# A change to a kernel

A Trainium2 kernel in raw Bass for eight cores. Each change is traced through the code before it is run; then its result is given, and at the end why.

## The inputs

From the reference program:

~~~python
kernel_name = 'mk_vit_tower_postln_d1_tok_img256_r4_b70ae5'
~~~

The reference program's inputs, by name, type and shape, before any split over the cores:

~~~text
x: float32 [128, 64, 64, 3]
L0_tok_fc0_w: float32 [3, 32]
L0_tok_fc0_b: float32 [32]
L0_tok_sw0: float32 [32, 32, 20, 20]
L0_tok_cw0: float32 [32, 32]
L0_tok_cb0: float32 [32]
L0_tok_sw1: float32 [32, 32, 20, 20]
L0_tok_cw1: float32 [32, 32]
L0_tok_cb1: float32 [32]
L0_tok_sw2: float32 [32, 32, 20, 20]
L0_tok_cw2: float32 [32, 32]
L0_tok_cb2: float32 [32]
L0_tok_sw3: float32 [32, 32, 20, 20]
L0_tok_cw3: float32 [32, 32]
L0_tok_cb3: float32 [32]
L0_tok_fc1_w: float32 [32, 64]
L0_tok_fc1_b: float32 [64]
L0_tok_fc2_w: float32 [64, 1]
L0_tok_fc2_b: float32 [1]
L0_attn_Wk: float32 [64, 64]
L0_attn_Wv: float32 [64, 64]
L0_attn_Wr: float32 [64, 64]
L0_attn_Wo: float32 [64, 64]
L0_attn_Wk_ffn: float32 [64, 256]
L0_attn_Wv_ffn: float32 [256, 64]
L0_attn_Wr_ffn: float32 [64, 64]
L0_attn_g1: float32 [64]
L0_attn_b1: float32 [64]
L0_attn_g2: float32 [64]
L0_attn_b2: float32 [64]
L0_attn_spatial_decay: float32 [64]
L0_attn_spatial_first: float32 [64]
L0_ffn_W1: float32 [64, 256]
L0_ffn_b1: float32 [256]
L0_ffn_Wg: float32 [256, 8]
L0_ffn_bg: float32 [8]
L0_ffn_Wd: float32 [8, 256, 64]
L0_ffn_bd: float32 [8, 64]
~~~

## The kernel

This version passes the check below. Parts that the changes do not touch are left out, as marked.

~~~python
from contextlib import ExitStack
import numpy as np
import concourse.bass as bass
from concourse import mybir
F32 = mybir.dt.float32
ALU = mybir.AluOpType
ACT = mybir.ActivationFunctionType
AX = mybir.AxisListType
B, HW, CH, MODES, LAYERS = 128, 64, 32, 20, 4
G = 16
CORES = B // G
PAIRS, QUADS = G // 2, G // 4
J = 4
OCTS = PAIRS // J
OCT = 2 * HW * HW
KR = 2 * MODES
HID, E = 256, 8
T64, CT = HW, HW
TOK, TILES = G * HW // 2, G * HW // 128
TAIL_W = (("ident", 128), ("wk", 128), ("wv", 128), ("wr", 128), ("wo", 128), ("wr_f", 128), ("wk_f", 2 * HID), ("w1", 2 * HID),
          ("wv_f", 2 * CT), ("wg", 2 * E), ("wd", 2 * E * CT), ("b1m", 2), ("bd", TOK), ("bg", TILES * E), ("rank", TILES * E),
          ("g1", 1), ("b1", 1), ("g2", 1), ("b2", 1), ("decay", 1), ("first", 1), ("eps", 1))
TAIL_WORDS = sum(words for name, words in TAIL_W)
NEG = -1e38
FC2_COLS = 15 + 32
FC = 128 + FC2_COLS
W_MODES = list(range(0, MODES, 2)) + list(range(1, MODES, 2))
def dft_tables():
    k, n = np.arange(MODES), np.arange(HW)
    ang = 2 * np.pi * np.outer(n, k) / HW
    cos, sin = np.cos(ang) / 8, np.sin(ang) / 8
    over_w = np.zeros((J, HW // 2, 2, 2, MODES // 2, 2, 2))
    over_h = np.zeros((2, HW, 2, 2, MODES))
    back_h = np.zeros((128, 2, 2, 4, 8))
    back_w = np.zeros((128, 2, HW))
    twice = np.where(k == 0, 1.0, 2.0)[:, None]
    for i in range(2):
        over_h[i, :, 0, 0], over_h[i, :, 0, 1] = cos, -sin
        over_h[i, :, 1, 0], over_h[i, :, 1, 1] = sin, cos
        rows = back_h[64 * i:64 * i + KR].reshape(4, 2, 5, 2, 2, 4, 8)
        c6, s6 = (a.T.reshape(4, 5, 4, 2, 8).transpose(0, 1, 3, 2, 4) for a in (cos, sin))
        rows[:, 0, :, :, 0], rows[:, 1, :, :, 0] = c6, -s6
        rows[:, 0, :, :, 1], rows[:, 1, :, :, 1] = s6, c6
        back_w[64 * i:64 * i + MODES, i], back_w[64 * i + 32:64 * i + 32 + MODES, i] = (twice * cos.T)[W_MODES], (-twice * sin.T)[W_MODES]
    for i in range(J):
        for odd in range(2):
            over_w[i, :, odd, 0, :, i // 2, i % 2], over_w[i, :, odd, 1, :, i // 2, i % 2] = cos[:32, odd::2], -sin[:32, odd::2]
    return {"t_over_w": over_w.reshape(128, J * KR), "t_over_h": over_h.reshape(128, 2 * KR),
            "t_back_h": back_h.reshape(128, 128),
            "t_back_w": back_w.reshape(128, 128),
            "t_quads": np.repeat(np.eye(4), CH, axis=0), "t_ones": (np.arange(128) % CH == 24).astype(float).reshape(128, 1)}
def build(nc, t, out):
    with ExitStack() as ctx:
        def sem(name):
            return ctx.enter_context(nc.semaphore(name))
        MODE_WORDS = CH // 2 * KR * G + 2 * 5 * MODES * CH
        fc0_w = ctx.enter_context(nc.sbuf_tensor("fc0_parts", [128, 256], F32))[:, :]
        WORDS = 53208 - 256 - MODE_WORDS
        arena = ctx.enter_context(nc.sbuf_tensor("arena", [128, WORDS], F32))
        with nc.sbuf_tensor("modes", [128, MODE_WORDS], F32) as modes:
            pass
        parts = ctx.enter_context(nc.sbuf_tensor("parts", [128, MODE_WORDS], F32))
        ps = ctx.enter_context(nc.psum_tensor("ps", [128, 8, 512], F32))
        top = [0]
        def take(n):
            top[0] += n
            assert top[0] <= WORDS, top
            return arena[:, top[0] - n:top[0]]
        over_w, over_h, back_h, back_w = take(J * KR), take(2 * KR), take(128), take(128)
        cwb = take(129)
        cw, cb = cwb[:, 0:128], cwb[:, 128:129]
        biases = take(3)
        fc0_b, fc1_b, fc2_b = (biases[:, i:i + 1] for i in range(3))
        x = take(OCTS * OCT)
        TW = 4096
        T = [take(TW), take(TW)]
        gel = [modes[:, 1024 * i:1024 * i + 1024] for i in range(8)] + [T[0][:, 1024 * (i % 4):1024 * (i % 4) + 1024] for i in range(24)]
        XT = take(4096)
        Xt = [XT[:, 1024 * i:1024 * i + 1024] for i in range(4)] + [T[0][:, 1024 * i:1024 * i + 1024] for i in range(2)]
        Z = arena[:, top[0] - 8192:top[0]]
        Y = modes[:, 0:CH // 2 * KR * G]
        VW = MODES * CH
        V = [T[0][:, VW * g:VW * g + VW] for g in range(5)] + [Y[:, 8192 + VW * g:8192 + VW * g + VW] for g in range(3)]
        ZS = [Y[:, 0:8192], Z]
        SW = 5 * 8 * CH
        stage = take(SW)
        SF = 5 * MODES * CH
        S = modes[:, MODE_WORDS - 2 * SF:MODE_WORDS - SF]
        W = [take(8 * 128) for a in range(5)] + [T[1][:, a * 1024:(a + 1) * 1024] for a in range(4)] + [T[0][:, 2560:3584]]
        W_ALL = arena[:, top[0] - 5 * 1024:top[0]]
# ... lines 91 to 94 left out
        XQ = MODE_WORDS - SF
# ... lines 96 to 100 left out
        SLOTS = 4
# ... lines 102 to 105 left out
        NCONST = 4
# ... lines 107 to 115 left out
        staged, w_spread, a_spread = [sem(f"staged{i}") for i in range(3)], sem("w_spread"), sem("a_spread")
        mix_ps, s_sb = sem("mix_ps"), sem("s_sb")
        v_loaded, v_first = [sem(f"v_loaded{i}") for i in range(PAIRS)], sem("v_first")
        z_ps, z_dve, o_ps = sem("z_ps"), sem("z_dve"), sem("o_ps")
# ... lines 120 to 132 left out
        def bank(i):
            return ps[:, i, :]
        Y_RING, F2_PAIRS, S_RING, Z_PAIRS = (4, 5, 6, 7), (0, 2), (4, 5, 6, 7), (4, 6)
        OUT_PAIRS, LAST_PAIRS = (0, 2) * 5 + (4, 6, 0, 2, 4, 6), (0, 2) * 8
        HID_RING, EX_RING, TP_BANKS = (0, 1, 2, 4), (3, 5, 6), ((0, 7), (6, 0), (6, 0))
        WARM_FIRST = 10
        WARM = (3, 1, 11, 3, 1, 4, 1, 1)
        FC_ORDER = tuple(range(0, 16, 2)) + tuple(range(1, 16, 2)) + tuple(range(16, 32))
        FC1_PAIRS, FC2_BANK = (4, 6) * 4 + (4, 6, 2) * 8, 0
        def fc_block(n):
            return G * (n % 2) + n // 2
        def r(ap):
            return ap.bitcast(mybir.dt.float32r)
        def out_pair(l, n):
            return (LAST_PAIRS if l == LAYERS - 1 else OUT_PAIRS)[n]
        def bank8(i):
            return ps[:, i, :].rearrange("p (h w) -> p h w", h=8)
        def load_x(eng):
            for s in range(SLOTS):
                src = t["x"][s // 2, :, 2048 * (s % 2):2048 * (s % 2) + 2048].rearrange("p (q f) -> q p f", q=4)
                eng.dma_start(xq[:, 512 * s:512 * s + 512], src).then_inc(xin_loaded[s], 16)
        def x0_half(s, i, half):
            h0 = 32 * (s % 2) + 16 * half
            return x[:, s // 2 * OCT:(s // 2 + 1) * OCT].rearrange("p (h i w) -> p i h w", h=HW, i=2)[:, i, h0:h0 + 16, :]
        def x0_psum(g, half):
            b = X0_BANKS[g] + 2 * half
            return ps[:, b:b + 2, :].rearrange("p b (h w) -> p (b h) w", w=HW)
        def xcols(c, i):
            o, k = divmod(c, 8)
            return x[:, o * OCT:(o + 1) * OCT].rearrange("p (h i w) -> p i h w", h=HW, i=2)[:, i, 8 * k:8 * k + 8, :]
        ACT_SPREADS = {7: 4, 12: 6}
        POOL_SPREADS = {n: i + 1 for i, n in enumerate(n for n in range(15) if n not in ACT_SPREADS)}
        def x_rows(l, u, hh):
            return (l - 1) * 32 + 24 + 16 * (u // 2) + 8 * (hh + 1)
        FOLDS = [(u, hh) for u in range(2) for hh in range(2)] + [(u, hh) for hh in range(2) for u in (2, 3)]
        TURNS = (0, 1, 2, 3, 4, 6, 5, 7)
        DVE_FOLDS = (12, 13)
        def half_sums(eng, ops, l, q, done):
            e, odd = l * 16 + q, q % 2
            u, hh = FOLDS[q // 2]
            if q >= 6:
                eng.wait_ge(t_sb, l * 16 + 2 * TURNS.index((q - 6) // 2) + q % 2 + 1)
            else:
                eng.wait_ge(t_sb, l * 16)
            eng.wait_ge(x_ready, x_rows(l, u, hh))
            src = x[:, u // 2 * OCT:(u // 2 + 1) * OCT].rearrange(
                "p (h i v w) -> p i v h w", h=HW, i=2, v=2)[:, u % 2, :, 32 * hh:32 * hh + 32, :]
            ops.tensor_tensor(halves[e % 6].rearrange("p (h w) -> p h w", w=32), src[:, 0], src[:, 1],
                              ALU.subtract if odd else ALU.add).then_inc(done, 1)
        def spread(n, by_act=False):
            tt, a = divmod(n, 5)
            Q = 4 if tt < 2 else 2
# ... lines 185 to 194 left out
        def s_part(s, tt, a):
            return s[:, a * 640:a * 640 + 640].rearrange("p (o y) -> p o y", o=CH)[:, :, 8 * tt:min(8 * tt + 8, MODES)]
        def z_pair(n):
            return Z_PAIRS[n % 2]
        def z_turn(n):
            g, oh = divmod(n, 2)
            j0 = 4 * (g // 2 % 2) + g % 2
            dst = ZS[g // 4].rearrange("p (h j o e) -> p j o h e", h=16, j=8, e=2)
            return dst[:, j0:j0 + 3:2, 16 * oh:16 * oh + 16], ps[:, z_pair(n):z_pair(n) + 2, :]
        def load_v(eng, g, c0=0, c1=VW, loaded=None):
            for kk in range(2):
                p0 = 4 * (g // 2) + 2 * kk + g % 2
                src = S[p0:p0 + 113:16, :].rearrange("p (a f) -> p a f", a=5)[:, :, c0:c1]
                eng.dma_start(V[g][64 * kk:64 * kk + KR, c0:c1], src).then_inc(loaded or v_loaded[g], 16)
        tail_w = W_ALL[:, 0:TAIL_WORDS]
        c0, cut = 0, {}
# ... lines 211 to 214 left out
        (dev, hT, decay_t, v_sb, r_sb, top_now, carry_e, new_e, past_e, now_e,
         past_p, now_v, den, x1, hx, r2_sb, vf_sb, moe, res) = bufs[:19]
        kk, hid = x[:, 19 * TOK:23 * TOK], x[:, 23 * TOK:27 * TOK]
        o_all, q_all, p_all = (x[:, 27 * TOK + (TOK + 8) * i:27 * TOK + (TOK + 8) * i + TOK + 1] for i in range(3))
        hid_hi, hid_lo, wd_hi, wd_lo = (parts[:, i:i + n] for i, n in ((0, 2048), (2048, 2048), (4096, 1024), (5120, 1024)))
        PROD, POOL_SUMS = (E + 1) * CT, TILES - 2
        ACT_PRODUCTS = (3, 6)
# ... lines 222 to 228 left out
        def starts(ap):
            return ap.rearrange("p (q t) -> p q t", t=T64)[:, :, 0:1]
        def by_row(ap):
            return ap.rearrange("p (m h) -> p h m", h=4)
        def by_tile(ap):
            return ap.rearrange("p (h m) -> p h m", h=4)
        def part(ap, h):
            return ap[:, 128 * h:128 * h + 128]
        def products(n):
            acts = len([m for m in ACT_PRODUCTS if m <= n])
            return (prod_act, acts) if n in ACT_PRODUCTS else (prod_sb, n + 1 - acts)
        def gated_tile(n):
            return 2 * (n % 4) + n // 4
        def tail_tensor(pe):
            mm = nc.tensor.matmul
            def keep_warm(n):
                for _ in range(n):
                    mm(bank(3), cut["ident"], cut["wd"][:, 0:TOK], start=True, stop=True)
            def turn(i, src):
                for h in range(4):
                    pe.wait_ge(ln_in, 2 * i + h // 2 + 1)
                    ins = nc.tensor.transpose(part(bank(TP_BANKS[i][h // 2]), h % 2), part(src, h), cut["ident"])
                    if h % 2:
                        ins.then_inc(tp_ps, 1)
            def hidden(w, filled):
                for i in range(2):
                    for m in range(2):
                        c = HID * i + 128 * m
                        mm(bank(HID_RING[2 * i + m]), cut[w][:, c:c + 128], hT, start=True, stop=True).then_inc(filled, 1)
            pe.wait_ge(tail_loaded, 16)
            keep_warm(WARM[0])
            turn(0, dev)
            keep_warm(WARM[1])
            pe.wait_ge(hT_sb, 2)
            for b, w in ((1, "wk"), (2, "wv"), (4, "wr")):
                mm(bank(b), cut[w], hT, start=True, stop=True).then_inc(kvr_ps, 1)
            keep_warm(WARM[2])
            pe.wait_ge(y_in, 1)
            for h in range(4):
                mm(part(bank(5), h), by_row(past_p)[:, h], cut["wo"], start=True, stop=True).then_inc(wo_ps, 1)
            keep_warm(WARM[3])
            turn(1, dev)
            keep_warm(WARM[4])
            pe.wait_ge(hT_sb, 4)
            hidden("wk_f", kf_ps)
            for h in range(4):
                mm(part(bank(7), h), part(hT, h), cut["wr_f"], start=True, stop=True).then_inc(r2_ps, 1)
            for i in range(2):
                pe.wait_ge(kk_sb, 2 * i + 2)
                for h in range(4):
                    for m in range(2):
                        c = 64 * (2 * h + i)
                        f = TOK * (2 * i + m)
                        ins = mm(bank(5)[:, c:c + 64], part(kk[:, f:f + TOK], h), cut["wv_f"][:, 64 * m:64 * m + 64],
                                 start=m == 0, stop=m == 1)
            ins.then_inc(vf_ps, 1)
            keep_warm(WARM[5])
            turn(2, dev)
            keep_warm(WARM[6])
            pe.wait_ge(hT_sb, 6)
            hidden("w1", w1_ps)
            keep_warm(WARM[7])
            for i in range(2):
                pe.wait_ge(hid_sb, 2 * i + 2)
                for h in range(4):
                    for m in range(2):
                        k, f = 2 * h + i, TOK * (2 * i + m)
                        ins = mm(bank(7)[:, E * k:E * k + E], part(hid[:, f:f + TOK], h), cut["wg"][:, E * m:E * m + E],
                                 start=m == 0, stop=m == 1)
            ins.then_inc(lg_ps, 1)
            pe.wait_ge(wd_split, 4)
            for n in range(TILES):
# ... lines 301 to 305 left out
                for m in range(2):
                    f, w = TOK * (2 * i + m), slice(TOK * m, TOK * m + TOK)
                    hi, lo = (r(part(a[:, f:f + TOK], h)) for a in (hid_hi, hid_lo))
                    mm(o, hi, r(wd_hi[:, w]), start=m == 0, stop=False)
                    mm(o, hi, r(wd_lo[:, w]), start=False, stop=False)
                    ins = mm(o, lo, r(wd_hi[:, w]), start=False, stop=m == 1)
                ins.then_inc(ex_ps, 1)
                if n == 1:
                    pe.wait_ge(gates_in, 1)
                    nc.tensor.transpose(bank(0)[0:64, 0:128], gate, cut["ident"]).then_inc(gT_ps, 1)
                    mm(bank(1), cut["ident"], dev, start=True, stop=False)
                    pe.wait_ge(gT_sb, 1)
                    mm(bank(1), gT[0:64, :], cut["bd"][0:64, :], start=False, stop=True).then_inc(bd_ps, 1)
        def tail_scalar(act):
            tables = [0]
            def table(f):
                nc.scalar.activation(spare[:, tables[0]:tables[0] + 1], cut["eps"], f)
                tables[0] += 1
            def norm(i):
                act.wait_ge(var_in, i + 1)
                nc.scalar.activation(rstd, mv.rearrange("p (k s) -> p k s", s=2)[:, :, 1], ACT.Sqrt,
                                     bias=cut["eps"]).then_inc(std_in, 1)
            def turned(i, dst, gain=1.0, bias=0.0):
                for k in range(2):
                    act.wait_ge(tp_ps, 2 * i + k + 1)
                    src = bank(TP_BANKS[i][k])[:, 0:256].rearrange("p (h m) -> p h m", h=2)
                    nc.scalar.activation(dst[:, 2 * k:2 * k + 2], src, ACT.Identity, scale=gain, bias=bias).then_inc(hT_sb, 1)
# ... lines 333 to 350 left out
            for f in range(4):
                act.wait_ge(kf_ps, f + 1)
                nc.scalar.activation(kk[:, TOK * f:TOK * f + TOK], bank(HID_RING[f]), ACT.Relu).then_inc(relu_sb, 1)
            act.wait_ge(r2_ps, 4)
            nc.scalar.activation(r2_sb, bank(7), ACT.Sigmoid).then_inc(sig_sb, 1)
# ... lines 356 to 379 left out
        def tail_gpsimd(pool):
            pool.wait_ge(tail_loaded, 16)
            pool.wait_ge(ht_sb, 1)
            for m in range(2):
                w = slice(TOK * m, TOK * m + TOK)
                nc.gpsimd.tensor_tensor(r(wd_hi[:, w]), cut["wd"][:, w], zero.to_broadcast([128, TOK]),
                                        ALU.add).then_inc(wd_split, 1)
# ... lines 387 to 408 left out
        def tail_vector(dve):
            steps, norms = [0], [0]
            def step(ins):
                steps[0] += 1
                ins.then_inc(dve_step, 1)
                dve.wait_ge(dve_step, steps[0])
            tt, stt = nc.vector.tensor_tensor, nc.vector.scalar_tensor_tensor
            reduce = nc.vector.tensor_reduce
            def tile(ap, k):
                return ap[:, CT * k:CT * k + CT]
            def moments(src, k):
                return nc.vector.bn_stats(bn[:, 6 * k:6 * k + 6], tile(src, k))
            def aggregate(k):
                return nc.vector.bn_aggr(mv[:, 2 * k:2 * k + 2], bn[:, 6 * k:6 * k + 6])
            def tiles(ap):
                return ap.rearrange("p (k c) -> p k c", c=CT)
            def normalise(src, dst, done):
                norms[0] += 1
                dve.wait_ge(var_in, norms[0])
                means = mv.rearrange("p (k s) -> p k s", s=2)[:, :, 0:1]
                tt(tiles(dst), tiles(src), means.to_broadcast([128, TILES, CT]), ALU.subtract).then_inc(centred, 1)
                dve.wait_ge(std_in, norms[0])
                step(nc.vector.reciprocal(rstd, rstd))
                dve.wait_ge(centred, norms[0])
                for i in range(2):
                    half, k = dst[:, TOK // 2 * i:TOK // 2 * (i + 1)], slice(TILES // 2 * i, TILES // 2 * (i + 1))
                    scale = rstd[:, k].rearrange("p (k o) -> p k o", o=1).to_broadcast([128, TILES // 2, CT])
                    tt(tiles(half), tiles(half), scale, ALU.mult).then_inc(done, 1)
            def layer_norm(src, dst, done):
                for k in range(TILES):
                    ins = moments(src, k)
                step(ins)
                for k in range(TILES):
                    ins = aggregate(k)
                ins.then_inc(var_in, 1)
                normalise(src, dst, done)
# ... lines 445 to 482 left out
            for f in range(4):
                dve.wait_ge(relu_sb, f + 1)
                k = kk[:, TOK * f:TOK * f + TOK]
                tt(k, k, k, ALU.mult).then_inc(kk_sb, 1)
            dve.wait_ge(vf_ps, 1)
# ... lines 488 to 492 left out
            for f in range(4):
                c = slice(TOK * f, TOK * f + TOK)
                dve.wait_ge(hid_sb, f + 1)
                step(nc.vector.tensor_copy(r(hid_hi[:, c]), hid[:, c]))
                tt(r(hid_lo[:, c]), hid[:, c], hid_hi[:, c], ALU.subtract).then_inc(hid_lo_sb, 1)
            def te(ap):
                return ap.rearrange("p (k e) -> p k e", e=E)
            def over_e(ap):
                return ap.rearrange("p (k o) -> p k o", o=1).to_broadcast([128, TILES, E])
# ... lines 502 to 514 left out
            def product(n):
                k = gated_tile(n)
                dve.wait_ge(ex_ps, n + 1)
                tt(prod[k][:, CT:PROD].rearrange("p (e c) -> p e c", e=E), bank(EX_RING[n % 3]).rearrange("p (e c) -> p e c", e=E),
                   gate[:, E * k:E * k + E].rearrange("p (e o) -> p e o", o=1).to_broadcast([128, E, CT]),
                   ALU.mult).then_inc(prod_sb, 1)
            def expert_sum(n):
                k = gated_tile(n)
                dve.wait_ge(bd_sb, 1)
                if n < POOL_SUMS:
                    dve.wait_ge(summed, n + 1)
                else:
                    dve.wait_ge(*products(n))
                m = 1 + (E // 2 if n < POOL_SUMS else E)
                step(reduce(tile(moe, k), prod[k][:, 0:CT * m].rearrange("p (e c) -> p c e", e=m), AX.X, ALU.add))
                step(moments(moe, k))
                return aggregate(k)
            product(0)
            dve.wait_ge(gT_ps, 1)
            nc.vector.tensor_copy(gT[0:64, :], bank(0)[0:64, 0:128]).then_inc(gT_sb, 1)
            product(1)
            for n in range(2, TILES):
                if n not in ACT_PRODUCTS:
                    product(n)
                expert_sum(n - 2)
            expert_sum(TILES - 2)
            expert_sum(TILES - 1).then_inc(var_in, 1)
            normalise(moe, res, out_ready)
        @block.gpsimd
        def _(pool):
            pool.dma_start(biases, t["fc_b"]).then_inc(biases_loaded, 16)
            pool.dma_start(quads, t["t_quads"]).then_inc(quads_loaded, 16)
            nc.gpsimd.memset(zero, 0.0).then_inc(gated, 1)
            pool.wait_ge(gated, 1)
            def fold(l, quarters):
                for q in quarters:
                    half_sums(pool, nc.gpsimd, l, q, halves_sb)
            pool.wait_ge(quads_loaded, 16)
            pool.wait_ge(staged[0], 16)
            for n in range(5):
                spread(n)
            for l in range(LAYERS):
                pool.wait_ge(staged[1], l * 16 + 16)
                pool.wait_ge(y_ps, l * 32 + 32)
                for n in (5, 6, 8, 9):
                    spread(n)
                pool.wait_ge(staged[2], l * 16 + 16)
                for n in (10, 11, 13, 14):
                    pool.wait_ge(mix_ps, l * 15 + n - 9)
                    spread(n)
                if l + 1 < LAYERS:
                    pool.wait_ge(staged[0], l * 16 + 32)
                    for n in range(5):
                        spread(n)
                    pool.wait_ge(v_first, 32 * (l + 1))
                    for g in range(PAIRS):
                        pool.wait_ge(v_loaded[g], 32 * (l + 1))
                    fold(l + 1, [q for q in range(16) if q not in DVE_FOLDS])
            tail_gpsimd(pool)
        @block.sync
        def _(sp):
            load_x(sp)
            for dst, name in ((over_w, "t_over_w"), (over_h, "t_over_h"),
                              (back_h, "t_back_h"), (back_w, "t_back_w")):
                sp.dma_start(dst, t[name]).then_inc(consts, 16)
            sp.dma_start(stage, t["sw"][0, 0:128]).then_inc(staged[0], 16)
            sp.wait_ge(w_spread, 5)
            sp.dma_start(stage, t["sw"][0, 128:256]).then_inc(staged[1], 16)
            for l in range(LAYERS):
                if l:
                    sp.wait_ge(x_ready, l * 32 + 24)
                sp.dma_start(cwb, t["cwb"][l]).then_inc(layer_w, 16)
                sp.wait_ge(w_spread, l * 13 + 9)
                sp.wait_ge(a_spread, l * 6 + 4)
                sp.dma_start(stage[0:64, :], t["sw"][l, 256:320]).then_inc(staged[2], 16)
                sp.wait_ge(s_sb, l * 15 + 15)
                load_v(sp, 0, 0, VW // 2, v_first)
                load_v(sp, 0, VW // 2, VW)
                for g in range(2, PAIRS):
                    load_v(sp, g)
                sp.wait_ge(w_spread, l * 13 + 13)
                if l + 1 < LAYERS:
                    sp.wait_ge(a_spread, l * 6 + 6)
                    sp.dma_start(stage, t["sw"][l + 1, 0:128]).then_inc(staged[0], 16)
                    sp.wait_ge(w_spread, l * 13 + 18)
                    sp.dma_start(stage, t["sw"][l + 1, 128:256]).then_inc(staged[1], 16)
            sp.wait_ge(mix_ps, LAYERS * 15)
            sp.dma_start(tail_w, t["tail_w"]).then_inc(tail_loaded, 16)
            sp.wait_ge(v_first, 32 * LAYERS)
            for g in range(PAIRS):
                sp.wait_ge(v_loaded[g], 32 * LAYERS)
            sp.dma_start(fc_raw, t["fc_w"]).then_inc(fc_loaded, 16)
            for i in range(2):
                sp.dma_start(fc2_w[1][64 * i:64 * i + 64, :], t["fc_w"][64 - 64 * i:128 - 64 * i, 128:FC]).then_inc(fc_loaded, 16)
            for i in range(2):
                c = slice(TOK // 2 * i, TOK // 2 * (i + 1))
                sp.wait_ge(out_ready, i + 1)
                sp.dma_start(out[:, c], res[:, c]).then_inc(stored, 16)
            sp.wait_ge(stored, 32)
        @block.tensor
        def _(pe):
            mm = nc.tensor.matmul
            pe.wait_ge(idle_ready, 1)
            for n in range(WARM_FIRST):
                mm(bank(1), idle[:, 0:128], idle, start=True, stop=True)
            pe.wait_ge(fc0_negated, 1)
            def fold0(g):
                s, i = FOLD0[g]
                pe.wait_ge(xq_ready, s + 1)
                for odd in range(2):
                    for v in range(2):
                        for q in range(4):
                            rows = slice(32 * q, 32 * q + 32)
                            o = bank(FOLD0_BANKS[g] + q)[:, 256 * odd:256 * odd + 256].rearrange("p (h w) -> p h w", w=32)
                            w = (fc0_n if odd and v else fc0_w)[rows, 128 * i:128 * i + 128]
                            src = xq[rows, 512 * s:512 * s + 512].rearrange("p (h v w) -> p v h w", v=2, w=32)[:, v]
                            m = mm(o, w, src, start=v == 0, stop=v == 1)
                m.then_inc(fold0_ps, 1)
            def x0(g):
                s, i = X0_ORDER[g]
                for q in range(4):
                    rows = slice(32 * q, 32 * q + 32)
                    m = mm(bank(X0_BANKS[g] + q), fc0_w[rows, 128 * i:128 * i + 128], xq[rows, 512 * s:512 * s + 512],
                           start=True, stop=True)
                m.then_inc(x0_ps, 1)
            def fc1(k):
                if k == 4:
                    pe.wait_ge(x_ready, 144)
                if k == 5:
                    pe.wait_ge(x_ready, 152)
                if k:
                    pe.wait_ge(g_sb, 2 * k if k < 5 else 2 * k - 1)
                for j in range(4):
                    for e in (2 * k, 2 * k + 1):
                        rows, a, c0 = slice(32 * j, 32 * j + 32), (j + e) % 2, 512 * fc_block(FC_ORDER[e])
                        ins = mm(bank(FC1_PAIRS[e] + j // 2)[64 * a:64 * a + 64, :], fc1_w[rows, 64 * (j % 2):64 * (j % 2) + 64],
                                 x[rows, c0:c0 + 512], start=True, stop=True)
                ins.then_inc(fc1_ps, 1)
            def fc2(b):
                for half in range(2):
                    for v in (2 * b, 2 * b + 1):
                        e, q = FC_ORDER.index(v), 2 * half + v % 2
                        ins = mm(bank(FC2_BANK)[32 * q:32 * q + 32, :], fc2_w[e % 2][:, 15 - b:47 - b],
                                 gel[e][:, 512 * half:512 * half + 512], start=b == 0, stop=b == G - 1)
                ins.then_inc(fc2_ps, 1)
            fold0(0)
            fold0(1)
            for g in range(2, 5):
                pe.wait_ge(t_sb, 2 * g - 2)
                fold0(g)
            for l in range(LAYERS):
                pe.wait_ge(consts, 16 * NCONST)
                for u in range(4):
                    if l == 0 and u == 2:
                        pe.wait_ge(t_sb, 10)
                        fold0(5)
                        pe.wait_ge(y_sb, 16)
                        fold0(6)
                        pe.wait_ge(t_sb, 12)
                        fold0(7)
                    pe.wait_ge(t_sb, l * 16 + 4 * (u + 1) if l else (8, 8, 14, 16)[u])
                    for k in range(8):
                        n = 8 * u + k
                        if l and n in (0, 2):
                            pe.wait_ge(x_ready, l * 32 + 22 + n)
                        if n >= 4:
                            pe.wait_ge(y_sb, l * 32 + n - 3)
                        for c in range(2):
                            o = bank(Y_RING[n % 4])[:, 160 * c:160 * c + 160].rearrange("p (x v m) -> p x v m", x=2, v=2)
                            for odd in range(2):
                                for p in range(0, 128, 64):
                                    c0 = odd * 2048 + (2 * k + c) * 128
                                    m = mm(o[p:p + 64, :, odd], T[u % 2][:, c0 + p // 64:c0 + 128:2], over_w[:, 80 * odd:80 * odd + 80],
                                           start=True, stop=True)
                        m.then_inc(y_ps, 1)
                for n in range(6):
                    tt, k2 = divmod(n, 2)
                    if n == 0:
                        pe.wait_ge(y_sb, l * 32 + 32)
                        if l:
                            pe.wait_ge(x_ready, l * 32 + 24)
                    if l == 0 and n in (1, 2, 3, 4):
                        if n > 1:
                            pe.wait_ge(x_ready, 4 * (n - 1))
                        x0(n - 1)
                    if n >= 2:
                        pe.wait_ge(xt_sb, l * 6 + n - 1)
                    for out_ri in range(2):
                        for ri in range(2):
                            for q in range(4 if tt < 2 else 2):
                                for e in range(2):
                                    rows, t0, c0 = slice(64 * e, 64 * e + 64), MODES * (2 * ri + out_ri), (MODES * ri + 8 * tt + 2 * q + k2) * 256
                                    m = mm(bank(F2_PAIRS[n % 2] + e)[32 * q:32 * q + MODES, 256 * out_ri:256 * out_ri + 256],
                                           over_h[rows, t0:t0 + MODES], Y[rows, c0:c0 + 256], start=ri == 0, stop=ri == 1)
                    m.then_inc(f2_ps, 1)
                for n in range(15):
                    tt, a = divmod(n, 5)
                    P = 128 if tt < 2 else 64
                    pe.wait_ge(xt_sb, l * 6 + 2 * tt + 2)
                    if n in ACT_SPREADS:
                        pe.wait_ge(a_spread, l * 6 + ACT_SPREADS[n])
                    else:
                        pe.wait_ge(w_spread, l * 13 + POOL_SPREADS[n])
                    if l == 0 and n == 0:
                        pe.wait_ge(x_ready, 16)
                    if n >= 4:
                        pe.wait_ge(s_sb, l * 15 + n - 3)
                    for b in range(4):
                        for k2 in range(2):
                            c0 = (5 * b + a) // 2 * 64 + (5 * b + a) % 2
                            lhsT = Xt[2 * tt + k2][0:P, c0:c0 + 63:2]
                            o = bank(S_RING[n % 4])[32 * b:32 * b + 32, 0:2 * P].rearrange("p (q k o) -> p q k o", k=2, o=CH)
                            c1 = (2 * b + k2) * 128
                            m = mm(o[:, :, k2], lhsT, W[n % 10][0:P, c1:c1 + P], start=True, stop=True)
                    m.then_inc(mix_ps, 1)
                def back_over_h(n):
                    g, oh = divmod(n, 2)
                    if n == 0:
                        pe.wait_ge(v_first, 32 * (l + 1))
                    else:
                        pe.wait_ge(v_loaded[g], 32 * (l + 1))
                    if n >= 2:
                        pe.wait_ge(z_dve, l * 16 + n - 1)
                    for kk in range(2):
                        rows = slice(64 * kk, 64 * kk + KR)
                        o = bank(z_pair(n) + (kk ^ g // 2 % 2)).rearrange("p (o m) -> p o m", o=16)[:, :, 0:MODES]
                        m = mm(o, back_h[rows, :], V[g][rows, VW // 2 * oh:VW // 2 * oh + VW // 2], start=True, stop=True)
                    m.then_inc(z_ps, 1)
                def channels(m):
                    if m and (m < 5 or l == LAYERS - 1):
                        pe.wait_ge(x_ready, l * 32 + 24 + 4 * m)
                    elif m:
                        pe.wait_ge(x_ready, l * 32 + 24 + 4 * m - 4)
                    for g in range(2):
                        for i in range(2):
                            for a in range(2):
                                rows, cols = (slice(64 * b, 64 * b + 64) for b in (a, a ^ i))
                                ins = mm(bank8(out_pair(l, 2 * m + i) + g)[cols], cw[rows, rows],
                                         xcols(2 * m + g, i)[rows], start=True, stop=False)
                    ins.then_inc(c_ps, 1)
                def finish(n):
                    o, k, i = n // 8, n // 2 % 4, n % 2
                    pe.wait_ge(z_dve, l * 16 + 8 * o + 4 * i + 4)
                    pe.wait_ge(c_ps, l * 8 + n // 2 + 1)
                    for h in range(8):
                        for a in range(2):
                            z0 = (4 * k + h // 2) * 512 + (4 * i + 2 * a) * 64 + h % 2
                            for g in range(2):
                                q, cols = slice(64 * g, 64 * g + 64), slice(64 * a, 64 * a + 64)
                                m = mm(bank(out_pair(l, n) + g)[cols, 64 * h:64 * h + 64],
                                       ZS[o][q, z0:z0 + 127:2], back_w[q, q], start=False, stop=h == 7)
                    m.then_inc(o_ps, 2)
                if l == 0:
                    x0(4)
                    pe.wait_ge(s_sb, 15)
                    x0(5)
                    for g in (6, 7):
                        pe.wait_ge(x_ready, 2 * g + 6)
                        pe.wait_ge(x0_dve, g - 5)
                        x0(g)
                    pe.wait_ge(x_ready, 24)
                    pe.wait_ge(x0_dve, 4)
                pe.wait_ge(layer_w, l * 16 + 16)
                channels(0)
                for n in range(6):
                    back_over_h(n)
                finish(0)
                back_over_h(6)
                back_over_h(7)
                finish(1)
                for n in range(1, 8):
                    if n < 5:
                        back_over_h(6 + 2 * n)
                        back_over_h(7 + 2 * n)
                    elif l == LAYERS - 1:
                        if n == 5:
                            pe.wait_ge(fc_loaded, 48)
                        fc1(n - 5)
                    channels(n)
                    finish(2 * n)
                    finish(2 * n + 1)
            fc1(3)
            fc1(4)
            for k in range(5, 16):
                fc1(k)
                pe.wait_ge(g_sb, 2 * k)
                for b in (2 * k - 10, 2 * k - 9) if k < 9 else (k - 1,):
                    fc2(b)
            pe.wait_ge(g_sb, 2 * G)
            fc2(G - 1)
            tail_tensor(pe)
        @block.scalar
        def _(act):
            act.dma_start(fc0_raw, t["fc0_w"]).then_inc(fc0_loaded, 16)
            act.dma_start(ones, t["t_ones"]).then_inc(ones_loaded, 16)
            act.wait_ge(fcb_zeroed, 1)
            for i in range(2):
                act.dma_start(fc0_n[24:121:32, 128 * i:128 * i + 128],
                              t["fc_b"][:, 0:1].rearrange("p o -> o p").to_broadcast([4, 128]),
                              allow_slow_non_contiguous=True).then_inc(fc0_loaded, 16)
            act.wait_ge(ones_loaded, 16)
            for s in range(SLOTS):
                act.wait_ge(xin_loaded[s], 16)
                c = slice(512 * s, 512 * s + 512)
                nc.scalar.activation(xq[:, c], xq[:, c], ACT.Identity, bias=ones).then_inc(xq_ready, 1)
            act.wait_ge(biases_loaded, 16)
            def x0(g, half):
                act.wait_ge(x0_ps, g + 1)
                nc.scalar.activation(x0_half(*X0_ORDER[g], half), x0_psum(g, half), ACT.Identity).then_inc(x_ready, 2)
            for l in range(LAYERS):
                act.wait_ge(consts, 16 * NCONST)
                if l:
                    act.wait_ge(w_spread, l * 13)
                for n in range(32):
                    u, k = divmod(n, 8)
                    act.wait_ge(y_ps, l * 32 + n + 1)
                    dst = Y.rearrange("p (k c i) -> p c k i", c=CH // 2, i=G)
                    src = bank(Y_RING[n % 4])[:, 0:320].rearrange("p (c k i) -> p c k i", c=2, i=J)
                    nc.scalar.activation(dst[:, 2 * k:2 * k + 2, :, 4 * u:4 * u + 4], src, ACT.Identity).then_inc(y_sb, 1)
                if l == 0:
                    for g in range(4):
                        x0(g, 0)
                        x0(g, 1)
                act.wait_ge(quads_loaded, 16)
                act.wait_ge(staged[1], l * 16 + 16)
                spread(7, by_act=True)
                act.wait_ge(staged[2], l * 16 + 16)
                act.wait_ge(mix_ps, l * 15 + 3)
                spread(12, by_act=True)
                act.wait_ge(s_sb, l * 15 + 15)
                load_v(act, 1)
                if l == 0:
                    for g in range(4, 8):
                        x0(g, 0)
                act.wait_ge(layer_w, l * 16 + 16)
                def fc_gelu(e):
                    act.wait_ge(fc1_ps, e // 2 + 1)
                    if e >= 12:
                        act.wait_ge(fc2_ps, FC_ORDER[e - 4] // 2 + 1)
                    pair = ps[:, FC1_PAIRS[e]:FC1_PAIRS[e] + 2, :].rearrange("p b f -> p (b f)")
                    nc.scalar.activation(gel[e], pair, ACT.Gelu, bias=fc1_b).then_inc(g_sb, 1)
                for n in range(16):
                    act.wait_ge(o_ps, l * 32 + 2 * n + 2)
                    b = out_pair(l, n)
                    dst = x[:, 2048 * (n // 2):2048 * (n // 2) + 2048].rearrange("p (h i w) -> p i h w", i=2, w=HW)[:, n % 2]
                    src = ps[:, b:b + 2, :].rearrange("p g (h w) -> p (g h) w", w=HW)
                    nc.scalar.activation(dst, src, ACT.Gelu, bias=cb).then_inc(x_ready, 2)
                    if l == LAYERS - 1 and n in (9, 11, 13, 15):
                        fc_gelu(n - 9)
                        fc_gelu(n - 8)
            for e in range(8, 2 * G):
                fc_gelu(e)
            tail_scalar(act)
        @block.vector
        def _(dve):
            nc.vector.memset(idle, 0.0).then_inc(idle_ready, 1)
            nc.vector.memset(fc0_n, 0.0).then_inc(fcb_zeroed, 1)
            dve.wait_ge(fc0_loaded, 48)
            nc.vector.tensor_tensor(fc0_w, fc0_raw, fc0_n, ALU.add).then_inc(fc0_summed, 1)
            dve.wait_ge(fc0_summed, 1)
            nc.vector.tensor_scalar(fc0_n, fc0_w, -1.0, None, ALU.mult).then_inc(fc0_negated, 1)
            def turn0(g):
                s, i = FOLD0[g]
                dve.wait_ge(fold0_ps, g + 1)
                for odd in range(2):
                    src = ps[:, FOLD0_BANKS[g]:FOLD0_BANKS[g] + 4, 256 * odd:256 * odd + 256]
                    dst = T[i][:, 2048 * odd:2048 * odd + 2048].rearrange(
                        "p (c h e) -> p h c e", h=HW, e=2)[:, 32 * (s % 2):32 * (s % 2) + 32]
                    nc.vector.transpose(dst, src).then_inc(t_sb, 1)
            def turn(l, u, quarter):
                hh, odd = divmod(quarter, 2)
                q = 2 * FOLDS.index((u, hh)) + odd
                e = l * 16 + q
                if q in DVE_FOLDS:
                    dve.wait_ge(halves_dve, (l - 1) * 2 + q - 11)
                else:
                    dve.wait_ge(halves_sb, (l - 1) * 14 + (q if q < 12 else q - 2) + 1)
                src = halves[e % 6].rearrange("p (h w) -> p h w", w=32)
                dst = T[u % 2][:, 2048 * odd:2048 * odd + 2048].rearrange(
                    "p (c h e) -> p h c e", h=HW, e=2)[:, 32 * hh:32 * hh + 32]
                nc.vector.transpose(dst, src).then_inc(t_sb, 1)
            for g in range(8):
                if g in (4, 6):
                    dve.wait_ge(y_ps, 8 if g == 4 else 16)
                turn0(g)
            for l in range(LAYERS):
                for u in range(1, 4) if l else ():
                    if u == 1:
                        dve.wait_ge(o_ps, (l - 1) * 32 + 24)
                    if u >= 2:
                        if u == 2:
                            for q in DVE_FOLDS:
                                half_sums(dve, nc.vector, l, q, halves_dve)
                        dve.wait_ge(y_ps, l * 32 + 8 * (u - 1))
                    for quarter in range(4):
                        turn(l, u, quarter)
                for n in range(6):
                    M = 128 if n < 4 else 64
                    dve.wait_ge(f2_ps, l * 6 + n + 1)
                    b = F2_PAIRS[n % 2]
                    src = ps[0:M, b:b + 2, :].rearrange("p e (r c i) -> p r i c e", r=2, c=CH // 2)
                    dst = Xt[n][0:M].rearrange("p (h r i e) -> p r i h e", r=2, i=G, e=2)
                    for ri in range(2):
                        m = nc.vector.transpose(dst[:, ri], src[:, ri])
                    m.then_inc(xt_sb, 1)
                for n in range(15):
                    tt, a = divmod(n, 5)
                    w = 256 if tt < 2 else 128
                    dve.wait_ge(mix_ps, l * 15 + n + 1)
                    src = bank(S_RING[n % 4])[:, 0:w].rearrange("p (y o) -> p o y", o=CH)
                    nc.vector.tensor_copy(s_part(S, tt, a), src).then_inc(s_sb, 1)
                if l == 0:
                    for g in range(4, 8):
                        dve.wait_ge(x0_ps, g + 1)
                        nc.vector.tensor_copy(x0_half(*X0_ORDER[g], 1), x0_psum(g, 1)).then_inc(x0_dve, 1)
                dve.wait_ge(w_spread, l * 13 + 13)
                dve.wait_ge(a_spread, l * 6 + 6)
                for n in range(16):
                    dve.wait_ge(z_ps, l * 16 + n + 1)
                    dst, src = z_turn(n)
                    nc.vector.transpose(dst, src).then_inc(z_dve, 1)
                if l + 1 < LAYERS:
                    for quarter in range(4):
                        turn(l + 1, 0, quarter)
            dve.wait_ge(fc2_ps, G)
            nc.vector.tensor_scalar(ht, bank(FC2_BANK), fc2_b, None, ALU.add).then_inc(ht_sb, 1)
            dve.wait_ge(ht_sb, 1)
            tail_vector(dve)
def twice(a):
    n = a.shape[1]
    d = np.zeros((128, 2 * n), a.dtype)
    d[:64, :n], d[64:, n:] = a, a
    return d
def tail_weights(a):
    A, F = "L0_attn_", "L0_ffn_"
    halves = lambda w: w.reshape(2, 128, -1).transpose(1, 0, 2).reshape(128, -1)
    column = lambda v: np.tile(v, 2).reshape(128, 1)
    bd = np.zeros((128, TOK), a[F + "bd"].dtype)
    for k in range(TILES):
        bd[E * k:E * k + E, CT * k:CT * k + CT] = a[F + "bd"]
    w = {"ident": np.eye(128, dtype=np.float32), "wk": twice(a[A + "Wk"]), "wv": twice(a[A + "Wv"]), "wr": twice(a[A + "Wr"]),
         "wo": twice(a[A + "Wo"]), "wr_f": twice(a[A + "Wr_ffn"]), "wk_f": twice(a[A + "Wk_ffn"]),
         "w1": twice(a[F + "W1"]), "wv_f": halves(a[A + "Wv_ffn"]), "wg": halves(a[F + "Wg"]),
         "wd": halves(a[F + "Wd"].transpose(1, 0, 2)), "b1m": a[F + "b1"].reshape(2, 128).T, "bd": bd,
         "bg": np.tile(a[F + "bg"], (128, TILES)),
         "rank": np.tile(np.arange(E, 0, -1).astype(np.float32), (128, TILES)),
         "g1": column(a[A + "g1"]), "b1": column(a[A + "b1"]), "g2": column(a[A + "g2"]), "b2": column(a[A + "b2"]),
         "decay": column(a[A + "spatial_decay"]), "first": column(a[A + "spatial_first"]),
         "eps": np.full((128, 1), 1e-5, np.float32)}
    return np.concatenate([w[name] for name, words in TAIL_W], axis=1)
def laid_out(inputs):
    a = {k: np.asarray(v) for k, v in inputs.items()}
    x = a["x"].reshape(CORES, OCTS, J, 2, HW * HW, 3).transpose(0, 1, 3, 2, 5, 4).reshape(CORES, OCTS, 24, HW * HW)
    d = {}
    d["sw"] = np.stack([a[f"L0_tok_sw{l}"][..., W_MODES].reshape(CH, CH, 4, 5, 10, 2).transpose(4, 0, 3, 2, 5, 1).reshape(
        10 * CH, 5 * 8 * CH) for l in range(LAYERS)])
    F = a["x"].dtype
    d["fc0_w"] = np.zeros((128, 256), F)
    for q, i, j in np.ndindex(4, 2, J):
        row, col = 32 * q + 12 * i + 3 * j, 128 * i + CH * j
        d["fc0_w"][row:row + 3, col:col + CH] = a["L0_tok_fc0_w"]
    d["cwb"] = np.zeros((LAYERS, 128, 129), F)
    for l in range(LAYERS):
        for j in range(J):
            q = slice(CH * j, CH * j + CH)
            d["cwb"][l, q, q], d["cwb"][l, q, 128] = a[f"L0_tok_cw{l}"].T, a[f"L0_tok_cb{l}"]
    w1, w2 = a["L0_tok_fc1_w"], a["L0_tok_fc2_w"].reshape(64)
# ... lines 982 to 987 left out
    d["fc_b"] = np.stack([np.tile(a["L0_tok_fc0_b"], 4), np.tile(a["L0_tok_fc1_b"], 2),
# ... lines 989 to 994 left out
def kernel(**inputs):
    import concourse.bacc as bacc
    from concourse.bass_utils import run_bass_kernel_spmd
    nc = bacc.Bacc("TRN2", target_bir_lowering=False, num_devices=1)
    in_maps = laid_out(inputs)
    t = {k: nc.dram_tensor(k, v.shape, F32, kind="ExternalInput").ap() for k, v in in_maps[0].items()}
    out = nc.dram_tensor("out", (128, TOK), F32, kind="ExternalOutput").ap()
    build(nc, t, out)
    r = run_bass_kernel_spmd(nc, in_maps, core_ids=list(range(CORES)))
    h = np.stack([r.results[c]["out"] for c in range(CORES)])
    return h.reshape(CORES, 2, OCTS, 2, 16, 4, 2, CT).transpose(0, 2, 1, 3, 6, 4, 5, 7).reshape(B, HW, CT)
~~~

## The check

Each version is built for the chip and then run in the instruction-level simulator with its race detector on. The run must end, and the outputs must be finite and agree with the reference within bounds. A version can fail by a data race, a semaphore race, a deadlock, NaN or inf, wrong values, a read of memory that it has not written, or a refusal by the build. The simulator fills memory that was never written with NaN and refuses most reads of bytes that still belong to an earlier tile.

## Change 1, to the kernel above

~~~diff
--- before.py
+++ after.py
@@ -727,6 +727,9 @@
                             c1 = (2 * b + k2) * 128
                             m = mm(o[:, :, k2], lhsT, W[n % 10][0:P, c1:c1 + P], start=True, stop=True)
                     m.then_inc(mix_ps, 1)
+                def keep_warm(times):
+                    for _ in range(times):
+                        mm(bank(7), cw, x[:, OCTS * OCT - 512:], start=True, stop=True)
                 def back_over_h(n):
                     g, oh = divmod(n, 2)
                     if n == 0:
@@ -735,6 +738,11 @@
                         pe.wait_ge(v_loaded[g], 32 * (l + 1))
                     if n >= 2:
                         pe.wait_ge(z_dve, l * 16 + n - 1)
+                    if 0 < n < 8:
+                        for kk in range(2):
+                            rows = slice(64 * kk, 64 * kk + KR)
+                            o = bank(z_pair(n) + (kk ^ g // 2 % 2)).rearrange("p (o m) -> p o m", o=16)[:, :, MODES:32]
+                            mm(o, back_h[rows, :], x[rows, OCTS * OCT - 192:], start=True, stop=True)
                     for kk in range(2):
                         rows = slice(64 * kk, 64 * kk + KR)
                         o = bank(z_pair(n) + (kk ^ g // 2 % 2)).rearrange("p (o m) -> p o m", o=16)[:, :, 0:MODES]
@@ -776,6 +784,8 @@
                     pe.wait_ge(x0_dve, 4)
                 pe.wait_ge(layer_w, l * 16 + 16)
                 channels(0)
+                pe.wait_ge(s_sb, l * 15 + 12)
+                keep_warm(3)
                 for n in range(6):
                     back_over_h(n)
                 finish(0)
~~~

### Trace

**Step 1, the hunks.**
- Hunk 1 defines `keep_warm(times)` inside the layer loop of the tensor block. It writes all of bank 7 from `cw` and the last 512 columns of `x`, with no increment.
- Hunk 2, in `back_over_h`, adds two matmuls for n = 1..7. They write columns 20..31 of each 32-column block in the `z_pair(n)` banks, from `back_h` and the last 192 columns of `x`.
- Hunk 3, after `channels(0)`, adds a wait for `s_sb` at `l * 15 + 12` and then `keep_warm(3)`.

**Step 2, bank 7 at `keep_warm`.** Is any reader of bank 7 still open? `S_RING[n % 4]` gives bank 7 for mix n = 3, 7, 11. The copy of n = 11 raises `s_sb` to l*15+12, exactly the new wait. Copies 12, 13 and 14 read banks 4, 5 and 6, so they may run beside `keep_warm` without sharing a bank. The previous layer's gelu n = 15 reads pair 6, and `pe.wait_ge(x_ready, l * 32 + 24)` before the f2 matmuls covers it: 24 from x0, then 32 per layer. For l = 0 some `X0_BANKS` may include bank 7, and that table is not printed. ACT's x0 increments total 4*4 + 4*2 = 24 and DVE's total 4; `x_ready` 24 and `x0_dve` 4 are both waited before `channels(0)`. No reader is left.

**Step 3, can the new wait hang?** The 15 mix matmuls are issued earlier on PE, and the DVE copies depend only on `mix_ps`. Layer 0 has count 15 against 12; layer 3 needs 57 and reaches 60. Only DVE increments `s_sb`, in queue order, so the wait has one meaning and is met.

**Step 4, operands of `keep_warm`.** `cw` is [128,128] and arrives before `layer_w` l*16+16, waited just above. The next `cwb` load waits for `x_ready` at the next layer's full count, which follows later matmuls on PE. `x[:, 15872:16384]` is 512 fp32 columns, one bank. Its writers are gelu 14 and 15 of the previous layer, or x0, all covered by the waits in step 2. This layer's overwrite by gelu 14/15 waits for `o_ps` of `finish(14)`/`finish(15)`; the Trainium skill's TensorE page says matmuls complete in program order, so the read is over.

**Step 5, accumulation bits.** Does `start=True` in bank 7 clear an open group? `channels(0)` opened pairs 0 and 2, banks 0..3. The PSUM page of the Trainium skill limits the clear to the output's own bank. Banks 4..7 are next used by groups at `channels(5)` in layers 0..2, after the last added matmul (n = 7). The groups stay intact.

**Step 6, ordering of the added matmuls in `back_over_h`.**
- n = 1 uses banks 6 and 7. Of the mix copies, copy 14 was the last to read bank 6. n = 0 waited for `v_first`, whose DMA is issued after `sp.wait_ge(s_sb, l * 15 + 15)`, so copy 14 is done; the x0 readers of layer 0 are covered by the waits in step 2.
- n = 2 uses banks 4 and 5. The wait `z_dve >= l*16+1` precedes the insert, so turn 0 has read them.
- n = 7 waits for l*16+6, meaning turn 5 has read pair 6.

DVE reads pair n only after `z_ps`, raised by the later real matmul; PE order puts the added ones before it.

**Step 7, shapes.** The output is [128,16,12], 192 elements. The moving operand is `x[rows, 16192:16384]`, also 192, with 40 rows at partition 0 or 64. `back_h[rows, :]` has the same 40 rows. The existing neighbour has the same form with 16*20 = 320. All operands are SBUF fp32 into PSUM fp32, inside one bank.

**Step 8, does the new filler reach the result?** `z_turn` reads all 512 columns, so columns 20..31 are transposed into partitions 20..31 of each 32 in `ZS`. `finish` contracts over all 64 rows of `back_w[q, q]`. `back_w` starts as `np.zeros` and fills only 64i..64i+19 and 64i+32..64i+51, so the filler rows meet zero weights. That needs finite filler: it comes from finite tables and gelu or x0 outputs, and bank 7 from `cw` times `x`. Zero times finite gives zero.

**Step 9, does the real data survive?** The real matmuls come after the filler in the same bank and write columns 0..19 with `start=True`. The clear touches bits, not data, so both column sets stand. `keep_warm`'s result in bank 7 is overwritten by n = 1 completely: 20 + 12 columns per block. n = 0 is unchanged.

**Step 10, weighing.** No fault was found. The riskiest access is the full write of bank 7 while DVE may still be copying mix results, closed by `pe.wait_ge(s_sb, l * 15 + 12)`. The filler is closed by the zero rows of `back_w`. The forecast is a pass.

Verdict before the run: it passes the check (chance of passing: 91 in 100).

### Result

The version passed the check. It also gave the right result on a Trainium2 chip.

## Why change 1 passed

A near version failed with a data race:

~~~text
PsumBankConflict: PSUM bank conflict (core 0): PE WRITE(ps) and the earlier PE WRITE(ps) both use PSUM bank 5, partitions 0-31, and nothing orders them: the earlier instruction is PE instruction #733 and engine PE is only synchronized with PE instructions through #727. PSUM collision: two Tensor Engine matmuls from different row tiles (stationary operands at SBUF partitions 64 and 0, tiling mode 64x128) write the same PSUM bank quadrant (partitions 0-127 and 0-127) without ordering. The PE array runs different row tiles of one tiling mode concurrently; on trn2 this is NRT error 1004 (PSUM_COLLISION) at 4 or more fp32 columns per matmul and silently wrong sums at 1-2 columns.
[cut]
~~~

From that version to this one:

~~~diff
--- before.py
+++ after.py
@@ -742,5 +742,5 @@
                         for kk in range(2):
                             rows = slice(64 * kk, 64 * kk + KR)
-                            o = bank(z_pair(n) + kk).rearrange("p (o m) -> p o m", o=16)[:, :, MODES:32]
+                            o = bank(z_pair(n) + (kk ^ g // 2 % 2)).rearrange("p (o m) -> p o m", o=16)[:, :, MODES:32]
                             mm(o, back_h[rows, :], x[rows, OCTS * OCT - 192:], start=True, stop=True)
                     for kk in range(2):
~~~

The change breaks most easily at the two added matmuls in `back_over_h`. They share banks with the real matmuls that follow at once, and `kk` selects both the bank and the row tile: `rows` starts at partition 0 or 64.

The message gives the deciding rule: unordered matmuls from different row tiles of one tiling mode may not write one bank quadrant. The PSUM page agrees.

The line that holds is `o = bank(z_pair(n) + (kk ^ g // 2 % 2))`, the same selection as the real matmul. Each bank therefore gets filler and real data from one row tile.

The near version used `bank(z_pair(n) + kk)`. For n = 1..3, g is 0 or 1 and both formulas agree. For n = 4..7, g is 2 or 3 and the real banks swap. At n = 4 or 6, filler kk = 1 writes bank 5 from partition 64, then real kk = 0 writes bank 5 from partition 0. That matches the reported bank and partitions; n = 4 is the likely pair.

The swap between n = 2 and n = 4 is covered by `pe.wait_ge(z_dve, l * 16 + n - 1)`. Bank 7 under `keep_warm` is freed of the mix copies by `pe.wait_ge(s_sb, l * 15 + 12)`.

The trace in hindsight. The forecast was right. Steps 2 and 3 correctly close bank 7 against copy 11, with 57 awaited in layer 3 and 60 reached. Step 8 closes the filler against the zero rows of `back_w`.

The gap lies in steps 6 and 9. They close the added writes with PE order before the DVE read and with "in the same bank", but never compare the row tiles of filler and real matmul. That is the only thing the near version got wrong.

Step 2 met the left-out `X0_BANKS` but rested on printed waits. The pass settles the filler's finiteness and the `keep_warm` ordering for the simulator, and the chip result was right as well.

To carry over. When a filler matmul is added beside real ones that use row tiles at partitions 0 and 64, compute bank and start partition for both over every loop value, including where the bank choice swaps. Issue order on the Tensor Engine does not make two row tiles of one tiling mode safe in one bank quadrant.
